# Expert stage of the FFN: second-matmul weights split over two DMA queues, and gate one-hots cut into parts and interleaved with the first expert slots

A Trainium2 kernel in raw Bass, reviewed for correctness before it was run.

## The reference

~~~python
import numpy as np
import jax
import jax.numpy as jnp
def _softmax(x, axis=-1):
    return jax.nn.softmax(x, axis=axis)
def _gelu(x):
    return jax.nn.gelu(x, approximate=True)
def _silu(x):
    return jax.nn.silu(x)
def _sigmoid(x):
    return jax.nn.sigmoid(x)
def _layernorm(x, axis=-1, eps=1e-05):
    m = jnp.mean(x, axis=axis, keepdims=True)
    v = jnp.var(x, axis=axis, keepdims=True)
    return (x - m) / jnp.sqrt(v + eps)
def _scatter_add(tgt, idx, src, axis=0):
    return tgt.at[idx].add(src)
def _segment_sum(src, seg, n):
    return jax.ops.segment_sum(src, seg, n)
kernel_name = 'mk_gnn_ffn_d1_gnn_r16_6a6ccc'
def setup_inputs(seed: int=0):
    np.random.seed(seed)
    _w = jnp.asarray
    def _rec_inputs():
        import jax
        import jax.numpy as jnp
        _gk = jax.random.key(seed)
        x = -0.000364 + 1 * jax.random.normal(jax.random.fold_in(_gk, 1), (3125, 768), jnp.float32)
        src = jax.random.randint(jax.random.fold_in(_gk, 2), (50000,), 0, 3125, jnp.int32)
        dst = jax.random.randint(jax.random.fold_in(_gk, 3), (50000,), 0, 3125, jnp.int32)
        _o = jnp.argsort(dst, stable=True)
        src = src[_o]
        dst = dst[_o]
        return (x, src, dst)
    x, src, dst = _rec_inputs()
    def _L0_gnn_setup():
        import jax, jax.numpy as jnp
        import numpy as np
        N_NODES = 1250
        N_EDGES = 6250
        D_IN = 768
        NEG_SLOPE = 0.2
        def _gat_layer(x, W, attn_l, attn_r, bias, src, dst, num_heads, head_dim, use_elu):
            N = x.shape[0]
            z = (x @ W).reshape(N, num_heads, head_dim)
            el = jnp.sum(z * attn_l, axis=-1)
            er = jnp.sum(z * attn_r, axis=-1)
            e = jax.nn.leaky_relu(el[src] + er[dst], NEG_SLOPE)
            m = jax.ops.segment_max(e, dst, num_segments=N)
            ex = jnp.exp(e - m[dst])
            denom = jax.ops.segment_sum(ex, dst, num_segments=N)
            alpha = ex / denom[dst]
            msg = alpha[:, :, None] * z[src]
            out = jax.ops.segment_sum(msg, dst, num_segments=N)
            out = out + z
            out = out + bias.reshape(1, num_heads, head_dim)
            if use_elu:
                out = jax.nn.elu(out)
            return out.reshape(N, num_heads * head_dim)
        key = jax.random.key(seed)
        ks = jax.random.split(key, 16)
        node_features = jax.random.normal(ks[0], (N_NODES, D_IN), dtype=jnp.float32)
        src = jax.random.randint(ks[1], (N_EDGES,), 0, N_NODES)
        dst = jax.random.randint(ks[2], (N_EDGES,), 0, N_NODES)
        s = 1.0 / np.sqrt(D_IN)
        inp = {'node_features': node_features, 'src': src, 'dst': dst}
        heads = [(12, 64), (12, 64), (1, 768)]
        for i, (H, D) in enumerate(heads):
            inp[f'W{i}'] = jax.random.normal(ks[3 + 4 * i], (D_IN, H * D), dtype=jnp.float32) * s
            inp[f'al{i}'] = jax.random.normal(ks[4 + 4 * i], (H, D), dtype=jnp.float32) * s
            inp[f'ar{i}'] = jax.random.normal(ks[5 + 4 * i], (H, D), dtype=jnp.float32) * s
            inp[f'b{i}'] = jnp.zeros((H * D,), dtype=jnp.float32)
        return inp
    _L0_gnn_all = _L0_gnn_setup()
    _L0_gnn_in = {k: v for k, v in _L0_gnn_all.items() if k in ('W0', 'al0', 'ar0', 'b0', 'W1', 'al1', 'ar1', 'b1', 'W2', 'al2', 'ar2', 'b2')}
    del _L0_gnn_all
    def _L0_ffn_setup():
        import jax, jax.numpy as jnp
        import numpy as np
        B, S, H, F, E, TOP_K = (4, 128, 768, 192, 8, 2)
        key = jax.random.key(seed)
        ks = jax.random.split(key, 6)
        x = jax.random.normal(ks[0], (B, S, H), dtype=jnp.float32)
        Wr = jax.random.normal(ks[1], (E, H), dtype=jnp.float32) * 0.02
        Wi = jax.random.normal(ks[2], (E, F, H), dtype=jnp.float32) * 0.02
        bi = jnp.zeros((E, F), dtype=jnp.float32)
        Wo = jax.random.normal(ks[3], (E, H, F), dtype=jnp.float32) * 0.02
        bo = jnp.zeros((E, H), dtype=jnp.float32)
        return {'x': x, 'Wr': Wr, 'Wi': Wi, 'bi': bi, 'Wo': Wo, 'bo': bo}
    _L0_ffn_all = _L0_ffn_setup()
    _L0_ffn_in = {k: v for k, v in _L0_ffn_all.items() if k in ('Wr', 'Wi', 'bi', 'Wo', 'bo')}
    del _L0_ffn_all
    return {'x': x, 'src': src, 'dst': dst, 'L0_gnn_W0': _L0_gnn_in['W0'], 'L0_gnn_al0': _L0_gnn_in['al0'], 'L0_gnn_ar0': _L0_gnn_in['ar0'], 'L0_gnn_b0': _L0_gnn_in['b0'], 'L0_gnn_W1': _L0_gnn_in['W1'], 'L0_gnn_al1': _L0_gnn_in['al1'], 'L0_gnn_ar1': _L0_gnn_in['ar1'], 'L0_gnn_b1': _L0_gnn_in['b1'], 'L0_gnn_W2': _L0_gnn_in['W2'], 'L0_gnn_al2': _L0_gnn_in['al2'], 'L0_gnn_ar2': _L0_gnn_in['ar2'], 'L0_gnn_b2': _L0_gnn_in['b2'], 'L0_ffn_Wr': _L0_ffn_in['Wr'], 'L0_ffn_Wi': _L0_ffn_in['Wi'], 'L0_ffn_bi': _L0_ffn_in['bi'], 'L0_ffn_Wo': _L0_ffn_in['Wo'], 'L0_ffn_bo': _L0_ffn_in['bo']}
def reference(x, src, dst, L0_gnn_W0, L0_gnn_al0, L0_gnn_ar0, L0_gnn_b0, L0_gnn_W1, L0_gnn_al1, L0_gnn_ar1, L0_gnn_b1, L0_gnn_W2, L0_gnn_al2, L0_gnn_ar2, L0_gnn_b2, L0_ffn_Wr, L0_ffn_Wi, L0_ffn_bi, L0_ffn_Wo, L0_ffn_bo):
    import jax
    import jax.numpy as jnp
    def _L0_gnn_ref(node_features, W0, al0, ar0, b0, W1, al1, ar1, b1, W2, al2, ar2, b2, src, dst):
        import jax, jax.numpy as jnp
        import numpy as np
        N_NODES = 1250
        N_EDGES = 6250
        D_IN = 768
        NEG_SLOPE = 0.2
        def _gat_layer(x, W, attn_l, attn_r, bias, src, dst, num_heads, head_dim, use_elu):
            N = x.shape[0]
            z = (x @ W).reshape(N, num_heads, head_dim)
            el = jnp.sum(z * attn_l, axis=-1)
            er = jnp.sum(z * attn_r, axis=-1)
            e = jax.nn.leaky_relu(el[src] + er[dst], NEG_SLOPE)
            m = jax.ops.segment_max(e, dst, num_segments=N)
            ex = jnp.exp(e - m[dst])
            denom = jax.ops.segment_sum(ex, dst, num_segments=N)
            alpha = ex / denom[dst]
            msg = alpha[:, :, None] * z[src]
            out = jax.ops.segment_sum(msg, dst, num_segments=N)
            out = out + z
            out = out + bias.reshape(1, num_heads, head_dim)
            if use_elu:
                out = jax.nn.elu(out)
            return out.reshape(N, num_heads * head_dim)
        x = _gat_layer(node_features, W0, al0, ar0, b0, src, dst, 12, 64, True)
        x = _gat_layer(x, W1, al1, ar1, b1, src, dst, 12, 64, True)
        x = _gat_layer(x, W2, al2, ar2, b2, src, dst, 1, 768, False)
        return x
    def _L0_ffn_ref(x, Wr, Wi, bi, Wo, bo):
        import jax, jax.numpy as jnp
        import numpy as np
        B, S, H, F, E, TOP_K = (4, 128, 768, 192, 8, 2)
        xf = x.reshape(-1, x.shape[-1])
        router_logits = jnp.einsum('th,eh->te', xf, Wr)
        topk_vals, topk_idx = jax.lax.top_k(router_logits, TOP_K)
        routing_weights = jax.nn.softmax(topk_vals, axis=-1)
        h = jnp.einsum('th,efh->etf', xf, Wi) + bi[:, None, :]
        h = jax.nn.gelu(h, approximate=False)
        expert_out = jnp.einsum('etf,ehf->eth', h, Wo) + bo[:, None, :]
        expert_out = jnp.transpose(expert_out, (1, 0, 2))
        gathered = jnp.take_along_axis(expert_out, topk_idx[:, :, None], axis=1)
        out = jnp.einsum('tk,tkh->th', routing_weights, gathered)
        return out.reshape(x.shape)
    x = x + _L0_gnn_ref(_layernorm(x, axis=-1), L0_gnn_W0, L0_gnn_al0, L0_gnn_ar0, L0_gnn_b0, L0_gnn_W1, L0_gnn_al1, L0_gnn_ar1, L0_gnn_b1, L0_gnn_W2, L0_gnn_al2, L0_gnn_ar2, L0_gnn_b2, src, dst)
    x = x + _L0_ffn_ref(_layernorm(x, axis=-1)[None], L0_ffn_Wr, L0_ffn_Wi, L0_ffn_bi, L0_ffn_Wo, L0_ffn_bo)[0]
    return x
_drawn_inputs = setup_inputs
def setup_inputs(seed=0):
    import zlib
    import numpy as np
    out = dict(_drawn_inputs(seed))
    spreads = {'L0_gnn_b0': (0.0, 0.1),
     'L0_gnn_b1': (0.0, 0.1),
     'L0_gnn_b2': (0.0, 0.1),
     'L0_ffn_bi': (0.0, 0.8),
     'L0_ffn_bo': (0.0, 0.1)}
    factors = {'L0_gnn_ar0': 5.005, 'L0_gnn_ar1': 6.214}
    for name, (base, spread) in spreads.items():
        noise = np.random.default_rng([zlib.crc32(name.encode()), seed]).standard_normal(out[name].shape)
        drawn = base * np.exp(spread * noise) if base else spread * noise
        out[name] = jnp.asarray(drawn.astype(out[name].dtype))
    for name, factor in factors.items():
        out[name] = (out[name] * factor).astype(out[name].dtype)
    return out
~~~

## The kernel before

This version passed the check below.

Parts that the change does not touch are left out, as marked.

~~~python
from contextlib import ExitStack
import concourse.bass as bass
from concourse import mybir
F32 = mybir.dt.float32
F32R = mybir.dt.float32r
BF16 = mybir.dt.bfloat16
I32 = mybir.dt.int32
U32 = mybir.dt.uint32
U8 = mybir.dt.uint8
ALU = mybir.AluOpType
ACT = mybir.ActivationFunctionType
AX_X = mybir.AxisListType.X
P = 128
N, D = 3125, 768
NE = 50000
NB = -(-N // P)
NPAD = NB * P
LAST = N - (NB - 1) * P
KC = D // P
ET = -(-NE // P)
HEADS = (12, 12, 1)
HMAX = max(HEADS)
G = 5
NBUF = 4
IN_ARENA = 3
ER_LEAD = 3
LOW = 256
FREE = 3
U = G * NBUF
VISITS = ET + NB - 1
V = -(-VISITS // G) * G
NG = V // G
NI = -(-NG // NBUF)
LAST_GROUPS = NG - (NI - 1) * NBUF
ROW = D + HMAX
PITCH = -(-(D + 2 * HMAX) // 64) * 64
SLOT = D + 2 * HMAX
HALF = D // 2
SPLIT = ((2, 7, 12, 17), (2, 7, 12, 17), (2, 7, 12, 17))
RING = 6
EX, FF = 8, 192
F = EX * FF
FH = FF // 2
TOP = 2
LN_IN, LN_ADD, LN_OUT = 5, 5, 3
HELD = 12
NS = (TOP * N + EX * (P - 1)) // P
AHEAD_X = 4
EARLY = 16
K_ORDER = (1, 2, 3, 4, 5, 0)
NO_NODE = -1.0
SLOPE = 0.2
EPS = 1e-5
class Chain:
    def __init__(self, eng, sem):
        self.eng, self.sem, self.base, self.turns = eng, sem, 0, 0
    def link(self, instruction):
# ... lines 58 to 62 left out
    def follow(self):
        self.eng.wait_ge(self.sem, self.base + self.turns)
    def enter(self, turn, per):
        self.start, self.per, self.turns = self.base, per, turn * per
# ... lines 67 to 79 left out
def gnn_ffn(nc, x, edges, gnn, ffn, out):
    with ExitStack() as ctx:
        def sb(name, shape, dt=F32):
            return ctx.enter_context(nc.sbuf_tensor(name, shape, dt))
        def sem(name):
            return ctx.enter_context(nc.semaphore(name))
        table = [nc.dram_tensor(f"table{l}", (NPAD, PITCH), F32, kind="Internal").ap()
                 for l, h in enumerate(HEADS)]
        normed = nc.dram_tensor("normed", (NPAD, D), F32, kind="Internal").ap()
        local = nc.dram_tensor("local", (V, P), U8, kind="Internal").ap()
        mixed = [nc.dram_tensor(f"mixed{l}", (NPAD, D), F32, kind="Internal").ap() for l in range(3)]
        PS = ctx.enter_context(nc.psum_tensor("PS", [P, 8, 512], F32))
        with nc.sbuf_tensor("arena_h", [P, 2 * IN_ARENA * G * SLOT], BF16) as arena_h:
            pass
        arena = sb("arena", [P, IN_ARENA * G * SLOT])
        with nc.sbuf_tensor("W_rest_r", [P, 3, KC, D + 2 * HMAX], F32R) as W_rest_r:
            pass
        W = sb("W", [P, 3, KC, D + 2 * HMAX])
        with nc.sbuf_tensor("parts", [P, RING, 2, ROW], F32R) as parts:
            with nc.sbuf_tensor("S_weighted", [P, NBUF, G, P], F32) as S_weighted:
                pass
        with nc.sbuf_tensor("iota_i", [P, V], I32) as iota_i:
            pass
        with nc.sbuf_tensor("xT_rest", [P, 2, D], F32R) as xT_rest:
            with nc.sbuf_tensor("local_rows", [P, 4 * P], BF16) as local_rows:
                below = EX * 2 * 2 * HALF - KC * (D + 2 * HMAX) - 2 * D - 2 * P
                with nc.sbuf_tensor("below_W", [P, below], F32) as below_W:
                    with nc.sbuf_tensor("W_lead", [P, KC, D + 2 * HMAX], F32R) as W_lead:
# ... lines 108 to 113 left out
        W_REST = 3 * KC * (D + 2 * HMAX) - KC * F
# ... lines 115 to 142 left out
        with nc.sbuf_tensor("place_first", [P, TOP, EARLY, P], BF16) as place_first:
            pass
        S = sb("S", [P, NBUF, G, P], F32R)
        with nc.sbuf_tensor("local_b", [P, NBUF, G * P], U8) as local_b:
            with nc.sbuf_tensor("ST_b", [P, NBUF, G * P], BF16) as ST_b:
                pass
        ST = sb("ST", [P, NBUF, G, P])
        with nc.sbuf_tensor("place_last", [P, TOP, NB - EARLY, P], BF16) as place_last:
# ... lines 151 to 166 left out
        in0, in1, in2, xr, xT, x2 = (lambda q, j=j: rows_buf(j, q) for j in range(6))
        s_const = sem("s_const"); s_cload = sem("s_cload"); s_dst = sem("s_dst")
        s_prep = sem("s_prep"); s_cnt = sem("s_cnt"); s_tk = sem("s_tk"); s_tki = sem("s_tki")
        s_rows_k = sem("s_rows_k"); s_rows_f = sem("s_rows_f"); s_turned = sem("s_turned"); s_tables = sem("s_tables")
# ... lines 171 to 186 left out
        s_dl = sem("s_dl"); s_local = sem("s_local"); s_lb = [sem(f"s_lb{j}") for j in range(NBUF // 2)]
        s_S = sem("s_S"); s_apart = sem("s_apart"); s_ST = sem("s_ST"); s_er = sem("s_er"); s_pre = sem("s_pre")
        s_exp = sem("s_exp"); s_msg = sem("s_msg"); s_agg = sem("s_agg"); s_acc_free = [sem(f"s_acc_free{l}") for l in range(3)]
        s_sums = sem("s_sums"); s_sums_st = sem("s_sums_st")
        s_router = sem("s_router"); s_summed = sem("s_summed"); s_turnable = sem("s_turnable")
        s_ln_in = [sem(f"s_ln_in{j}") for j in range(LN_IN)]; s_bound = sem("s_bound")
        s_lg = sem("s_lg"); s_kept = [sem(f"s_kept{j}") for j in range(LN_OUT)]
        s_kept_x2 = [sem(f"s_kept_x2{j}") for j in range(LN_IN)]
        s_d = sem("s_d"); s_e = sem("s_e"); s_pairs = sem("s_pairs"); s_ranks = sem("s_ranks")
        s_onehots = sem("s_onehots"); s_slotted = sem("s_slotted"); s_numbered = sem("s_numbered"); s_tokens_p = sem("s_tokens_p"); s_routed = sem("s_routed")
        s_xg = [sem(f"s_xg{n}") for n in range(AHEAD_X)]; s_xgTp = sem("s_xgTp"); s_xgT = sem("s_xgT")
        s_up = sem("s_up"); s_gelu = sem("s_gelu"); s_hTp = sem("s_hTp"); s_hT = sem("s_hT"); s_down = sem("s_down")
        s_bi = sem("s_bi"); s_biased = sem("s_biased")
        s_y = sem("s_y"); s_added = [sem("s_added0"), sem("s_added1")]
        s_spare = sem("s_spare"); s_gated = sem("s_gated"); s_gates_p = sem("s_gates_p"); s_gates = sem("s_gates")
        s_dve = sem("s_dve"); s_acts = sem("s_acts"); s_pool = sem("s_pool"); s_den = sem("s_den"); s_tick_act = sem("s_tick_act"); s_tick_dve = sem("s_tick_dve")
        flat_PS = PS[:, :, :].rearrange("p b n -> p (b n)")
        AHEAD = U
        def sweep_nodes(eng, stages, chain=None, per=0, count=NB, rolled=True, start=0):
            def steps(i, ts):
                for t in ts:
                    for stage, lead in stages:
                        if i is not None or 0 <= t + lead < count:
                            stage(Block(t + lead, i))
            if not rolled:
                steps(None, range(-max(lead for _, lead in stages), count - min(lead for _, lead in stages)))
                return
            steps(None, range(start - max(lead for _, lead in stages), 2))
            trips = (count - 4) // 2
            with eng.Fori(1, 1 + trips) as i:
                if chain:
                    chain.enter(i - 1, per)
# ... lines 219 to 221 left out
            steps(None, range(2 + 2 * trips, count - min(lead for _, lead in stages)))
        def free_again(eng, b, sem, l):
            if b.reuse:
                eng.wait_ge(sem, b.n + (NB * l - 1))
        def W_low(l, k):
            return W_rest_r[:, l, k, 0:z_width(l)]
# ... lines 228 to 302 left out
        sizes = dict.fromkeys(("lg", "pairs", "upto", "other", "rank"), NB * EX)
        sizes |= dict.fromkeys(("one", "t"), TOP * NB * EX)
        sizes |= dict.fromkeys(("best", "v0", "v1", "d", "e"), NB)
        sizes |= dict.fromkeys(("place", "slot", "whole", "whole_i", "gates", "low_gates"), TOP * NB)
        sizes |= dict.fromkeys(("rising", "slots", "last_slot", "first_slot", "slots_i", "base"), EX)
        sizes |= dict.fromkeys(("expert", "number", "row", "spare", "spare_number"), NS)
# ... lines 309 to 315 left out
        def by_choice(name):
            return routing(name).rearrange("p (j m) -> p j m", j=TOP)
        def at_place(j, b):
            return place_first[:, j, b, :] if b < EARLY else place_last[:, j, b - EARLY, :]
        def at_slot():
            return arena_h[:, 8 * D:8 * D + TOP * NB * NS].rearrange("p (j b s) -> p j b s", j=TOP, b=NB)
        def numbers():
            at = 8 * D + TOP * NB * NS
            return arena_h[:, at:at + 2 * TOP * NB * NS].rearrange("p (w j b s) -> p w j b s", w=2, j=TOP, b=NB)
        def at_gate():
            at = 8 * D + 3 * TOP * NB * NS
            return arena_h[:, at:at + 3 * TOP * NB * NS].rearrange("p (w j b s) -> p w j b s", w=3, j=TOP, b=NB)
        def gate_parts():
            return erp[:, 0:3 * TOP * NB].rearrange("p (w j b) -> p w j b", w=3, j=TOP)
        def logits_turned(b):
            return ST[0:EX, b % 2, 0, :]
        def logits_bank(b):
            return 7 if b < EARLY else 6
        def expert_buf(at, size):
            at += 4 * D + TOP * NB * NS // 2
            return arena[:, at:at + size]
        def xT_lead(q):
            return S[:, :, :, :].rearrange("p a b c -> p (a b c)")[:, q * D:(q + 1) * D]
        def vectors(l, j):
            return ((sums[:, :], bias[:, :])[j], in1(j), in2(j))[l]
        def token_rows(n):
            return arena[:, n % AHEAD_X * D:(n % AHEAD_X + 1) * D]
        def token_xT(q):
            return expert_buf(q * D, D)
        def h_rows(q):
            return expert_buf(2 * D + q * FF, FF)
        def hT(q):
            return expert_buf(2 * D + 2 * FF + q * 2 * P, 2 * P)
        def erm_flat(l):
            return erm[:, :, :].rearrange("p b h -> p (b h)")[:, 0:NB * 2 * HEADS[l]]
        block = ctx.enter_context(nc.Block())
        @block.sync
        def _(sp):
            sp.wait_ge(s_const, 3)
            whole = NE // P
            for c in range(4):
                n = min(P, whole - c * P)
                sp.dma_start(tile_ends()[0:n, 2 * c:2 * c + 2], edges[c * P:c * P + n, 2 * P - 2:2 * P]).then_inc(s_dst, 16)
            for l, h in enumerate(HEADS):
                used = D + (2 * h if h > 1 else h)
                sp.dma_start(table[l][0:N, used:PITCH], x[:, used - D:PITCH - D]).then_inc(s_filled, 16)
                sp.dma_start(table[l][N:NPAD, used:PITCH], x[0:NPAD - N, used - D:PITCH - D]).then_inc(s_filled, 16)
            def load(l):
# ... lines 364 to 406 left out
            def load_sums(b):
                sp.wait_ge(s_sums_st, 16 * (NB * 2 + b + 2))
                if b >= LN_IN:
                    sp.wait_ge(*ln_stored(s_kept_x2, b - LN_IN, LN_IN))
                    sp.wait_ge(s_turnable, b - LN_IN + 1)
                sp.dma_start(ln_sum(b), mixed[2][b * P:(b + 1) * P, :]).then_inc(s_ln_in[b % LN_IN], 16)
            def load_kept(b):
# ... lines 414 to 421 left out
            for b in range(early):
                load_kept(b)
            for b in range(early, NB):
                load_kept(b)
                if b < NB - HELD:
                    load_sums(b)
            sp.wait_ge(s_turnable, NB)
            for b in range(NB - LN_IN, NB):
                sp.wait_ge(*ln_stored(s_kept_x2, b, LN_IN))
            sp.dma_start(WiT, ffn["Wi"]).then_inc(s_cload, 16)
            sp.dma_start(bi_rows, ffn["bi"].rearrange("e f -> (e f)").partition_broadcast(P)).then_inc(s_bi, 16)
            sp.dma_start(WoT[FH:FH + 1, :, :, 1, :],
                         ffn["bo"].rearrange("(o e) (c d) -> o e c d", o=1, c=2)).then_inc(s_cload, 16)
            sp.dma_start(WoT[0:FH, :, :, :, :], ffn["Wo"]).then_inc(s_cload, 16)
            for q in range(2):
                sp.wait_ge(s_added[q], 16 * (NS // 2))
        @block.gpsimd
        def _(pool):
            pc = Chain(pool, s_pool)
            nc.gpsimd.memset(tile_ends(), N + P * NB).then_inc(s_const, 3)
            pc.link(nc.gpsimd.memset(ident[:, :], 0.0))
            nc.gpsimd.affine_select(out=ident[:, :], in_=ident[:, :], compare_op=ALU.not_equal, fill=1.0, base=0,
                                    pattern=[[-1, P]], channel_multiplier=1).then_inc(s_const, 1)
            nc.gpsimd.memset(ones[:, :], 1.0).then_inc(s_const, 1)
            nc.gpsimd.memset(zeros[:, :], 0.0).then_inc(s_const, 1)
            nc.gpsimd.memset(zeros_h[:, :], 0.0).then_inc(s_const, 1)
# ... lines 448 to 477 left out
            def keep_rows(b):
                pool.wait_ge(s_turnable, b + 1)
                pool.sem_inc(s_tick)
                nc.gpsimd.dma_start(normed[b * P:(b + 1) * P, :], ln_out(b)).then_inc(s_kept[b % LN_OUT], 16)
# ... lines 482 to 534 left out
        def _(act):
# ... lines 536 to 544 left out
            for l in (1, 2):
                load_heads(l, s_al_next)
                load_weights(l)
            act.dma_start(WrT[:, :], ffn["Wr"]).then_inc(s_router, 16)
            def make_xT(l, banks):
                def xt(b):
# ... lines 551 to 593 left out
            def edge_sweep(l):
                H = HEADS[l]
# ... lines 596 to 646 left out
                def one_hots(g, jj):
# ... lines 648 to 655 left out
                    nc.scalar.activation(S[:, jj, :, :], apart[:, :, :], ACT.Relu, scale=-1.0,
                                         bias=ones[:, 0:1]).then_inc(s_S, 1)
                def body(i, last, first=False):
                    groups = LAST_GROUPS if last else NBUF
                    for jj in range(groups):
                        g = NBUF * i + jj
                        leading(g, i, jj)
                        if not (last and jj == groups - 1):
                            weights(g + 1, (jj + 1) % NBUF)
                        if jj or not first:
                            close_blocks(g - 1)
                        if H > 1 and (not last or jj + 2 < groups):
                            one_hots(g + 2, (jj + 2) % NBUF)
                if H > 1:
# ... lines 670 to 672 left out
                weights(0, 0)
                body(0, False, first=True)
                with act.Fori(1, NI - 1) as i:
                    body(i, False)
# ... lines 677 to 685 left out
            def normalise(b):
# ... lines 687 to 690 left out
                nc.scalar.activation(ln_out(b), ln_sum(b), ACT.Identity, scale=stats[:, b % 2, 15:16],
                                     bias=stats[:, b % 2, 14:15]).then_inc(s_turnable, 1)
            def keep_x2(b):
                act.wait_ge(s_summed, b + 1)
# ... lines 695 to 707 left out
                    act.wait_ge(s_lg, b - 1)
                nc.scalar.activation(logits_turned(b), ln_banks(b)[0:EX, 7 * P:8 * P], ACT.Copy).then_inc(s_lgT_rows, 1)
            for b in range(NB + 4):
                if b >= 4:
                    logits_rows(b - 4)
                if 1 <= b <= NB:
                    normalise(b - 1)
                if b < NB:
                    keep_x2(b)
                    deviation(b)
                if 2 <= b <= NB + 1:
                    turned_rows(b - 2)
            act.wait_ge(s_d, 1)
            nc.scalar.activation(routing("e"), routing("d"), ACT.Exp).then_inc(s_e, 1)
            for j in range(TOP):
                act.wait_ge(s_slotted, j + 1)
                nc.scalar.activation(numbers()[:, 1, j], at_slot()[:, j], ACT.Copy,
                                     scale=routing("own_number")[:, 0:1]).then_inc(s_numbered, 1)
            def gelu(b):
                act.wait_ge(s_biased, b.n + 1)
                nc.scalar.activation(h_rows(b.q), h_rows(b.q), ACT.Gelu).then_inc(s_gelu, 1)
            def copy_xT(b):
                act.wait_ge(s_xgTp, b.n + 1)
                if b.reuse:
                    act.wait_ge(s_up, b.n - 1)
# ... lines 733 to 735 left out
        def _(pe):
# ... lines 737 to 747 left out
            for c in range(4):
                n = min(P, V - c * P)
                last = nc.tensor.matmul(PS[0:n, 1, c:c + 1], entered()[:, c * P:c * P + n], ones[0:NB - 1, 0:1],
                                        start=True, stop=True)
            last.then_inc(s_tk, 1)
            pe.wait_ge(s_rows_f, 1)
            for j in range(2):
                for c in range(4):
                    n = min(P, V - c * P)
                    last = nc.tensor.transpose(PS[:, 2 + j, c * P:c * P + n],
                                               rows_f()[0:n, (2 * c + j) * P:(2 * c + j + 1) * P], ident[0:n, 0:n])
            last.then_inc(s_turned, 1)
            def turn_rows(l, banks):
                def turn(b):
                    pe.wait_ge(s_rows, b.n + (NB * l + 1))
                    free_again(pe, b, s_xT_rest, l)
                    if l and b.fixed and b.n < 2:
                        pe.wait_ge(s_acc_free[l - 1], NB + FREE - 1 + b.n)
                    for k in range(KC):
# ... lines 767 to 770 left out
            def node_sweep(l):
                def product(b, ks):
                    for k in ks:
                        if b.fixed and b.n == 0 and k == K_ORDER[-1]:
                            pe.wait_ge(s_W_rest, KC * (l + 1))
                        rows = [x[:, k * P:(k + 1) * P] for x in (xT_lead(b.q), xT_rest[:, b.q, :])]
                        W_parts = W_lead[:, k, 0:z_width(l)], W_low(l, k)
                        for x_part, W_part in ((0, 0), (0, 1), (1, 0)):
                            start, stop = k == K_ORDER[0] and x_part == W_part, k == K_ORDER[-1] and x_part == 1
                            nc.tensor.matmul(PS[:, 4 + 2 * b.q, :], rows[x_part], W_parts[W_part][:, 0:512],
                                             start=start, stop=stop)
# ... lines 782 to 794 left out
                H = HEADS[l]
# ... lines 796 to 800 left out
            def edge_sweep(l):
                H = HEADS[l]
# ... lines 803 to 866 left out
            def turn(b):
                pe.wait_ge(s_turnable, b + 1)
                if b >= 2:
                    pe.wait_ge(s_xT, NB * 3 + b - 1)
# ... lines 871 to 880 left out
            def logits_back(b):
                pe.wait_ge(s_lgT_rows, b + 1)
                nc.tensor.transpose(PS[:, logits_bank(b), b * EX:(b + 1) * EX], logits_turned(b), ident[0:EX, 0:EX]).then_inc(s_lg, 1)
            def ranks(b0, b1, part):
                pe.wait_ge(s_pairs, part)
                pairs = routing("pairs")[:, b0 * EX:b1 * EX]
                nc.tensor.matmul(PS[:, 5, 256 + b0 * EX:256 + b1 * EX], earlier[:, :], pairs, start=True, stop=True)
# ... lines 888 to 901 left out
                    ranks(0, EARLY, 1)
            ranks(EARLY, NB, 2)
            for j in range(TOP):
                pe.wait_ge(s_onehots, j + 1)
                pe.wait_ge(s_numbered, j + 1)
                for b in range(NB):
                    if b == EARLY:
                        pe.wait_ge(s_late_places, j + 1)
                    o = nc.tensor.matmul(PS[:, 6, 0:2 * NS], at_place(j, b), numbers()[:, :, j, b, :],
                                         start=(j == 0 and b == 0), stop=(j == TOP - 1 and b == NB - 1))
            o.then_inc(s_tokens_p, 1)
            def gates_of(j):
                pe.wait_ge(s_gated, j + 1)
                for b in range(NB):
                    o = nc.tensor.matmul(PS[:, 7, 0:3 * NS], at_place(j, b), at_gate()[:, :, j, b, :],
                                         start=(j == 0 and b == 0), stop=(j == TOP - 1 and b == NB - 1))
                if j == TOP - 1:
                    o.then_inc(s_gates_p, 1)
            pe.wait_ge(s_cload, 16 * 3)
            pe.wait_ge(s_routed, 1)
            pe.wait_ge(s_gates, 1)
            experts = [None, None, None]
            def turn_tokens(b):
                pe.wait_ge(s_xg[b.n % AHEAD_X], 16 * (b.n // AHEAD_X) + 16)
                if b.reuse or b.n:
                    pe.wait_ge(s_xgT, b.n)
                for k in range(KC):
                    o = nc.tensor.transpose(flat_banks(0)[:, k * P:(k + 1) * P], token_rows(b.n)[:, k * P:(k + 1) * P],
                                            ident[:, :])
                o.then_inc(s_xgTp, 1)
            def up(b):
                if b.q == 0:
                    experts[:] = nc.values_load_multi_w_load_instructions(
                        expert_at[0:1, bass.ds(b.turn, 1), 0:3].rearrange("o s j -> o (s j)"),
                        engines=[mybir.EngineType.PE], min_val=0, max_val=EX - 1,
                        skip_runtime_bounds_check_because="a sum of EX comparisons, limited to EX - 1")[1]
                e = experts[1 + b.q]
                to = PS[:, 2, b.q * 256:b.q * 256 + FF]
                pe.wait_ge(s_xgT, b.n + 1)
                if b.n:
                    pe.wait_ge(s_biased, b.n)
                for k in range(KC):
                    o = nc.tensor.matmul(to, token_xT(b.q)[:, k * P:(k + 1) * P], WiT[:, k, bass.ds(e * FF, FF)],
                                         start=(k == 0), stop=(k == KC - 1))
                o.then_inc(s_up, 1)
            def down(b):
                e = experts[1] if b.q == 0 else experts[2] if b.fixed and b.n == NS - 1 else experts[0]
                pe.wait_ge(s_hT, b.n + 1)
                pe.wait_ge(s_y, 3 if b.fixed and b.n == 1 else b.n + 1)
                flat = WoT[:, :, :, :, :].rearrange("p e c j d -> p (e c j d)")
                for c in range(2):
                    for j, rows in ((0, FH), (1, FH + 1)):
                        o = nc.tensor.matmul(PS[:, 4 + 2 * b.q + c, 0:HALF], hT(b.q)[0:rows, j * P:(j + 1) * P],
                                             flat[0:rows, bass.ds(e * (2 * D) + (2 * c + j) * HALF, HALF)],
                                             start=(j == 0), stop=(j == 1))
                o.then_inc(s_down, 1)
            def turn_hidden(b):
                pe.wait_ge(s_gelu, b.n + 1)
                if b.reuse:
                    pe.wait_ge(s_hT, b.n - 1)
                for j in range(2):
                    o = nc.tensor.transpose(PS[0:FH, 3, (2 * b.q + j) * P:(2 * b.q + j + 1) * P],
                                            h_rows(b.q)[:, j * FH:(j + 1) * FH], ident[:, :])
                o.then_inc(s_hTp, 1)
            for t in range(-1, NS + 1):
                for stage, lead in ((up, 0), (turn_tokens, 1), (down, -1), (turn_hidden, 0)):
                    if 0 <= t + lead < NS:
                        stage(Block(t + lead))
                    if stage is up and t in (0, 1):
                        gates_of(t)
        @block.vector
        def _(dve):
            dc = Chain(dve, s_dve)
            link = dc.link
            dve.wait_ge(s_const, 12)
            def augment(l, k, j):
                H = HEADS[l]
                link(nc.vector.tensor_tensor(product, W[:, l, k, 0:D], vectors(l, j), ALU.mult))
                link(nc.vector.tensor_reduce(W[:, l, k, D + j * H:D + (j + 1) * H],
                                             product.rearrange("p (h d) -> p h d", h=H), AX_X, ALU.add))
            product = x2(0)
            def augment_first(ks):
# ... lines 984 to 998 left out
            below = rows_f()[:, 0:(NB - 1) * 4].rearrange("p (b c) -> p b c", c=4)
            link(nc.vector.tensor_tensor(below, ends_f.unsqueeze(1).broadcast_to([P, NB - 1, 4]),
                                         enter.unsqueeze(2).broadcast_to([P, NB - 1, 4]), ALU.is_lt))
            nc.vector.tensor_reduce(tiles_below(), below, AX_X, ALU.add).then_inc(s_prep, 1)
            dve.wait_ge(s_w[0], 16)
# ... lines 1004 to 1081 left out
            def den_flat(l):
                return den[:, :, :].rearrange("p b h -> p (b h)")[:, 0:NB * HEADS[l]]
            def denominators(l, first=0, last=NB):
                some = den_flat(l)[:, first * HEADS[l]:last * HEADS[l]]
                dve.wait_ge(s_den, NB * l + last)
                link(nc.vector.tensor_scalar(some, some, 1.0e-37, None, ALU.max))
                link(nc.vector.reciprocal(some, some))
            def divided(b, u, l):
                H = HEADS[l]
# ... lines 1091 to 1098 left out
            def node_sweep(l):
                H = HEADS[l]
# ... lines 1101 to 1181 left out
                link(nc.vector.tensor_copy(part[1], e3))
                nc.vector.tensor_tensor(part[2], e3, part[1], ALU.subtract).then_inc(s_erm, 1)
            def edge_sweep(l):
                H = HEADS[l]
# ... lines 1186 to 1319 left out
            def summed(b):
# ... lines 1321 to 1329 left out
                if b >= 2:
                    dve.wait_ge(s_turnable, b - 1)
                st = stats[:, b % 2, :]
                nc.vector.bn_stats(st[:, 0:6], u[:, 0:HALF])
# ... lines 1334 to 1350 left out
            def choose(b0, b1, choices):
# ... lines 1352 to 1375 left out
                if b1 == NB:
                    last = one[:, :, n - 1, :]
                    link(ts(last, last, real, None, ALU.mult))
                tt(of_blocks(routing("pairs")), one[:, 0], one[:, 1], ALU.add).then_inc(s_pairs, 1)
                link(tt(routing("d")[:, b0:b1], v[1], v[0], ALU.subtract))
            def places_of_pairs(b0, b1, part):
                w = (b1 - b0) * EX
                cols = slice(b0 * EX, b1 * EX)
                upto, other, base = routing("upto")[:, 0:w], routing("other")[:, 0:w], routing("base")
                dve.wait_ge(s_ranks, part)
                link(nc.vector.tensor_copy(upto, PS[:, 5, cols]))
                if b0:
# ... lines 1388 to 1443 left out
            t = routing("t")[:, 0:EX * EX].rearrange("p (e f) -> p e f", f=EX)
            link(tt(t, not_above, slots.unsqueeze(1).broadcast_to([P, EX, EX]), ALU.mult))
            link(reduce(last_slot, t, AX_X, ALU.add))
            link(tt(first_slot, last_slot, slots, ALU.subtract))
            t = routing("t").rearrange("p (m e) -> p m e", e=EX)
            link(tt(t, routing("one").rearrange("p (m e) -> p m e", e=EX),
                    first_slot.unsqueeze(1).broadcast_to([P, TOP * NB, EX]), ALU.mult))
            link(reduce(routing("slot"), t, AX_X, ALU.add))
            link(tt(routing("slot"), routing("slot"), routing("whole"), ALU.add))
            for b in range(NB - LN_OUT, NB):
                dve.wait_ge(*ln_stored(s_kept, b, LN_OUT))
            for b in range(NB - LN_IN, NB):
                dve.wait_ge(*ln_stored(s_kept_x2, b, LN_IN))
            shape = [P, NB, NS]
            for j in range(TOP):
                tt(at_slot()[:, j], iota_row[:, 0:NS].unsqueeze(1).broadcast_to(shape),
                   by_choice("slot")[:, j].unsqueeze(2).broadcast_to(shape), ALU.is_equal).then_inc(s_slotted, 1)
                dve.wait_ge(s_slotted, j + 1)
                tt(numbers()[:, 0, j], at_slot()[:, j], iota_row[:, 0:NB].unsqueeze(2).broadcast_to(shape),
                   ALU.mult).then_inc(s_onehots, 1)
                one_hot_places(EARLY, NB, place_last, j)
# ... lines 1465 to 1467 left out
            link(ts(number, PS[:, 6, 0:NS], float(P), None, ALU.mult))
            link(tt(number, number, PS[:, 6, NS:2 * NS], ALU.add))
            ts(token_of[:, :], number, -1.0, 0.0, ALU.add, ALU.max).then_inc(s_routed, 1)
            ended = routing("ended")[0:1, :].rearrange("o (s e) -> o s e", e=EX)
            link(tt(ended, iota_row[0:1, 0:NS].unsqueeze(2).broadcast_to([1, NS, EX]),
                    last_slot[0:1, :].unsqueeze(1).broadcast_to([1, NS, EX]), ALU.is_ge))
            expert = routing("expert")[0:1, :]
            link(reduce(expert, ended, AX_X, ALU.add))
            link(ts(expert, expert, float(EX - 1), None, ALU.min))
            link(nc.vector.memset(expert_at[:, :, :], 0))
            link(tt(ended[:, 0:NS - 1, 0], expert[:, 1:NS], expert[:, 0:NS - 1], ALU.not_equal))
            link(ts(turns[0:1, 1:NS], ended[:, 0:NS - 1, 0], 16.0, None, ALU.mult))
            two = expert.rearrange("o (i s) -> o i s", s=2)
            link(nc.vector.tensor_copy(expert_at[0:1, :, 1:3], two))
            link(nc.vector.tensor_copy(expert_at[0:1, 1:NS // 2, 0:1], two[:, 0:NS // 2 - 1, 1:2]))
            link(tt(row, number, routing("spare_number"), ALU.subtract))
            link(nc.vector.scalar_tensor_tensor(out=row, in0=number, scalar=0.0, in1=row, op0=ALU.is_gt, op1=ALU.mult))
            tt(target_of[:, :], row, spare, ALU.add).then_inc(s_gates, 1)
            dve.wait_ge(s_e, 1)
            gates, low_gates = by_choice("gates"), by_choice("low_gates")
            parts_of_gate = [gate_parts()[:, w] for w in range(3)]
            link(ts(gates[:, 1], routing("e"), 1.0, None, ALU.add))
            link(nc.vector.reciprocal(gates[:, 0], gates[:, 1]))
            link(tt(gates[:, 1], routing("e"), gates[:, 0], ALU.mult))
            link(nc.vector.tensor_copy(parts_of_gate[0], gates))
            link(tt(low_gates, gates, parts_of_gate[0], ALU.subtract))
            link(nc.vector.tensor_copy(parts_of_gate[1], low_gates))
            link(tt(parts_of_gate[2], low_gates, parts_of_gate[1], ALU.subtract))
            gates_bank = PS[:, 5, 0:3 * TOP * NB].rearrange("p (w j b) -> p w j b", w=3, j=TOP)
            link(nc.vector.tensor_copy(gates_bank, gate_parts()))
            for j in range(TOP):
                shape = [P, 3, NB, NS]
                tt(at_gate()[:, :, j], at_slot()[:, j].unsqueeze(1).broadcast_to(shape),
                   gates_bank[:, :, j].unsqueeze(3).broadcast_to(shape), ALU.mult).then_inc(s_gated, 1)
            for q in range(2):
                link(nc.vector.memset(hT(q)[FH:FH + 1, :], 1.0))
            def sum_gates():
                dve.wait_ge(s_gates_p, 1)
                link(nc.vector.tensor_copy(gate_of[:, :], PS[:, 7, 0:NS]))
                for w in (1, 2):
                    link(tt(gate_of[:, :], gate_of[:, :], PS[:, 7, w * NS:(w + 1) * NS], ALU.add))
            def copy_y(b):
                if b.fixed and b.n == 0:
                    sum_gates()
                dve.wait_ge(s_down, b.n + 1)
                if b.reuse:
                    dve.wait_ge(s_added[b.q], 16 * b.turn)
                nc.vector.tensor_scalar(zr(b.q, D).rearrange("p (c d) -> p c d", c=2),
                                        PS[:, 4 + 2 * b.q:6 + 2 * b.q, 0:HALF], gate_of[:, bass.ds(b.n, 1)], None,
                                        ALU.mult).then_inc(s_y, 1)
            def copy_hT(b):
                dve.wait_ge(s_hTp, b.n + 1)
                if b.reuse:
                    dve.wait_ge(s_down, b.n - 1)
                nc.vector.tensor_copy(hT(b.q)[0:FH, :], PS[0:FH, 3, 2 * b.q * P:(2 * b.q + 2) * P]).then_inc(s_hT, 1)
            owners = [None, None]
            def add_bias(b):
                if b.q == 0:
                    owners[:] = nc.values_load_multi_w_load_instructions(
                        expert_at[0:1, bass.ds(b.turn, 1), 1:3].rearrange("o s j -> o (s j)"),
                        engines=[mybir.EngineType.DVE], min_val=0, max_val=EX - 1,
                        skip_runtime_bounds_check_because="a sum of EX comparisons, limited to EX - 1")[1]
                dve.wait_ge(s_up, b.n + 1)
                if b.reuse:
                    dve.wait_ge(s_hTp, b.n - 1)
                nc.vector.tensor_tensor(h_rows(b.q), PS[:, 2, b.q * 256:b.q * 256 + FF], bi_rows[:, bass.ds(owners[b.q] * FF, FF)],
                                        ALU.add).then_inc(s_biased, 1)
            dve.wait_ge(s_bi, 16)
            sweep_nodes(dve, [(add_bias, 0), (copy_y, -1), (copy_hT, 0)], count=NS)
_INS = ["x", "edges"] + [f"L0_gnn_{n}{i}" for i in range(3) for n in ("W", "al", "ar", "b")] + [
    f"L0_ffn_{n}" for n in ("Wr", "Wi", "bi", "Wo", "bo")]
def kernel(**inputs):
    import numpy as _np
    import concourse.bacc as _bacc
    from concourse.bass_utils import run_bass_kernel_spmd as _run
    nc = _bacc.Bacc("TRN2", target_bir_lowering=False, num_devices=1)
    arrays, args = {}, {}
    def laid_out(name):
        if name == "edges":
            a = _np.empty((2, ET * P), _np.int32)
# ... lines 1548 to 1556 left out
        if name == "L0_ffn_Wo":
            a = a.reshape(EX, 2, HALF, 2, FH).transpose(4, 0, 1, 3, 2)
        return _np.ascontiguousarray(a)
    for name in _INS:
        a = laid_out(name)
        arrays[f"in_{name}"] = a
        args[name] = nc.dram_tensor(f"in_{name}", a.shape, mybir.dt.from_np(a.dtype), kind="ExternalInput").ap()
    out = nc.dram_tensor("out_0", (NPAD + 2 * P, D), F32, kind="ExternalOutput").ap()
    gnn = [{n: args[f"L0_gnn_{n}{i}"] for n in ("W", "al", "ar", "b")} for i in range(3)]
    ffn = {n: args[f"L0_ffn_{n}"] for n in ("Wr", "Wi", "bi", "Wo", "bo")}
    gnn_ffn(nc, args["x"], args["edges"], gnn, ffn, out)
    r = _run(nc, [arrays], core_ids=[0])
    return r.results[0]["out_0"][0:N]
~~~

## The change

The change shortens the run-up to the expert sweep. The down-projection weights load per expert, half from the ACT queue after its whole layernorm loop and half from SP, and PE waits for them only at the first `down` instead of before the sweep. The gate one-hots are built one bf16 part at a time. The three parts of the second choice fall between the first bias adds and the hidden-copy on DVE, and PE's second gate accumulation moves behind `down(0)`. The PSUM copy of the gates moves from bank 5 to bank 6, because `down(0)` now writes banks 4 and 5 while it is still read.

~~~diff
--- before.py
+++ after.py
@@ -195,9 +195,9 @@
         s_d = sem("s_d"); s_e = sem("s_e"); s_pairs = sem("s_pairs"); s_ranks = sem("s_ranks")
         s_onehots = sem("s_onehots"); s_slotted = sem("s_slotted"); s_numbered = sem("s_numbered"); s_tokens_p = sem("s_tokens_p"); s_routed = sem("s_routed")
         s_xg = [sem(f"s_xg{n}") for n in range(AHEAD_X)]; s_xgTp = sem("s_xgTp"); s_xgT = sem("s_xgT")
         s_up = sem("s_up"); s_gelu = sem("s_gelu"); s_hTp = sem("s_hTp"); s_hT = sem("s_hT"); s_down = sem("s_down")
-        s_bi = sem("s_bi"); s_biased = sem("s_biased")
+        s_bi = sem("s_bi"); s_down_w = sem("s_down_w"); s_biased = sem("s_biased")
         s_y = sem("s_y"); s_added = [sem("s_added0"), sem("s_added1")]
         s_spare = sem("s_spare"); s_gated = sem("s_gated"); s_gates_p = sem("s_gates_p"); s_gates = sem("s_gates")
         s_dve = sem("s_dve"); s_acts = sem("s_acts"); s_pool = sem("s_pool"); s_den = sem("s_den"); s_tick_act = sem("s_tick_act"); s_tick_dve = sem("s_tick_dve")
         flat_PS = PS[:, :, :].rearrange("p b n -> p (b n)")
@@ -347,8 +347,11 @@
         def hT(q):
             return expert_buf(2 * D + 2 * FF + q * 2 * P, 2 * P)
         def erm_flat(l):
             return erm[:, :, :].rearrange("p b h -> p (b h)")[:, 0:NB * 2 * HEADS[l]]
+        def load_down(eng, first, last):
+            for e in range(first, last):
+                eng.dma_start(WoT[0:FH, e, :, :, :], ffn["Wo"][:, e, :, :, :]).then_inc(s_down_w, 16)
         block = ctx.enter_context(nc.Block())
         @block.sync
         def _(sp):
             sp.wait_ge(s_const, 3)
@@ -430,10 +433,10 @@
                 sp.wait_ge(*ln_stored(s_kept_x2, b, LN_IN))
             sp.dma_start(WiT, ffn["Wi"]).then_inc(s_cload, 16)
             sp.dma_start(bi_rows, ffn["bi"].rearrange("e f -> (e f)").partition_broadcast(P)).then_inc(s_bi, 16)
             sp.dma_start(WoT[FH:FH + 1, :, :, 1, :],
-                         ffn["bo"].rearrange("(o e) (c d) -> o e c d", o=1, c=2)).then_inc(s_cload, 16)
-            sp.dma_start(WoT[0:FH, :, :, :, :], ffn["Wo"]).then_inc(s_cload, 16)
+                         ffn["bo"].rearrange("(o e) (c d) -> o e c d", o=1, c=2)).then_inc(s_down_w, 16)
+            load_down(sp, EX // 2, EX)
             for q in range(2):
                 sp.wait_ge(s_added[q], 16 * (NS // 2))
         @block.gpsimd
         def _(pool):
@@ -716,8 +719,10 @@
                     keep_x2(b)
                     deviation(b)
                 if 2 <= b <= NB + 1:
                     turned_rows(b - 2)
+            act.wait_ge(s_turnable, NB)
+            load_down(act, 0, EX // 2)
             act.wait_ge(s_d, 1)
             nc.scalar.activation(routing("e"), routing("d"), ACT.Exp).then_inc(s_e, 1)
             for j in range(TOP):
                 act.wait_ge(s_slotted, j + 1)
@@ -910,15 +915,15 @@
                     o = nc.tensor.matmul(PS[:, 6, 0:2 * NS], at_place(j, b), numbers()[:, :, j, b, :],
                                          start=(j == 0 and b == 0), stop=(j == TOP - 1 and b == NB - 1))
             o.then_inc(s_tokens_p, 1)
             def gates_of(j):
-                pe.wait_ge(s_gated, j + 1)
+                pe.wait_ge(s_gated, 3 * (j + 1))
                 for b in range(NB):
                     o = nc.tensor.matmul(PS[:, 7, 0:3 * NS], at_place(j, b), at_gate()[:, :, j, b, :],
                                          start=(j == 0 and b == 0), stop=(j == TOP - 1 and b == NB - 1))
                 if j == TOP - 1:
                     o.then_inc(s_gates_p, 1)
-            pe.wait_ge(s_cload, 16 * 3)
+            pe.wait_ge(s_cload, 16)
             pe.wait_ge(s_routed, 1)
             pe.wait_ge(s_gates, 1)
             experts = [None, None, None]
             def turn_tokens(b):
@@ -945,8 +950,10 @@
                                          start=(k == 0), stop=(k == KC - 1))
                 o.then_inc(s_up, 1)
             def down(b):
                 e = experts[1] if b.q == 0 else experts[2] if b.fixed and b.n == NS - 1 else experts[0]
+                if b.fixed and b.n == 0:
+                    pe.wait_ge(s_down_w, 16 * (1 + EX))
                 pe.wait_ge(s_hT, b.n + 1)
                 pe.wait_ge(s_y, 3 if b.fixed and b.n == 1 else b.n + 1)
                 flat = WoT[:, :, :, :, :].rearrange("p e c j d -> p (e c j d)")
                 for c in range(2):
@@ -966,10 +973,12 @@
             for t in range(-1, NS + 1):
                 for stage, lead in ((up, 0), (turn_tokens, 1), (down, -1), (turn_hidden, 0)):
                     if 0 <= t + lead < NS:
                         stage(Block(t + lead))
-                    if stage is up and t in (0, 1):
-                        gates_of(t)
+                    if stage is up and t == 0:
+                        gates_of(0)
+                    if stage is down and t == 1:
+                        gates_of(1)
         @block.vector
         def _(dve):
             dc = Chain(dve, s_dve)
             link = dc.link
@@ -1492,14 +1501,16 @@
             link(nc.vector.tensor_copy(parts_of_gate[0], gates))
             link(tt(low_gates, gates, parts_of_gate[0], ALU.subtract))
             link(nc.vector.tensor_copy(parts_of_gate[1], low_gates))
             link(tt(parts_of_gate[2], low_gates, parts_of_gate[1], ALU.subtract))
-            gates_bank = PS[:, 5, 0:3 * TOP * NB].rearrange("p (w j b) -> p w j b", w=3, j=TOP)
+            gates_bank = PS[:, 6, 0:3 * TOP * NB].rearrange("p (w j b) -> p w j b", w=3, j=TOP)
             link(nc.vector.tensor_copy(gates_bank, gate_parts()))
-            for j in range(TOP):
-                shape = [P, 3, NB, NS]
-                tt(at_gate()[:, :, j], at_slot()[:, j].unsqueeze(1).broadcast_to(shape),
-                   gates_bank[:, :, j].unsqueeze(3).broadcast_to(shape), ALU.mult).then_inc(s_gated, 1)
+            def gates_at(j, part):
+                shape = [P, NB, NS]
+                tt(at_gate()[:, part, j], at_slot()[:, j], gates_bank[:, part, j].unsqueeze(2).broadcast_to(shape),
+                   ALU.mult).then_inc(s_gated, 1)
+            for part in range(3):
+                gates_at(0, part)
             for q in range(2):
                 link(nc.vector.memset(hT(q)[FH:FH + 1, :], 1.0))
             def sum_gates():
                 dve.wait_ge(s_gates_p, 1)
@@ -1519,8 +1530,10 @@
                 dve.wait_ge(s_hTp, b.n + 1)
                 if b.reuse:
                     dve.wait_ge(s_down, b.n - 1)
                 nc.vector.tensor_copy(hT(b.q)[0:FH, :], PS[0:FH, 3, 2 * b.q * P:(2 * b.q + 2) * P]).then_inc(s_hT, 1)
+                if b.fixed and b.n == 0:
+                    gates_at(1, 1)
             owners = [None, None]
             def add_bias(b):
                 if b.q == 0:
                     owners[:] = nc.values_load_multi_w_load_instructions(
@@ -1531,8 +1544,10 @@
                 if b.reuse:
                     dve.wait_ge(s_hTp, b.n - 1)
                 nc.vector.tensor_tensor(h_rows(b.q), PS[:, 2, b.q * 256:b.q * 256 + FF], bi_rows[:, bass.ds(owners[b.q] * FF, FF)],
                                         ALU.add).then_inc(s_biased, 1)
+                if b.fixed and b.n < 2:
+                    gates_at(1, 2 * b.n)
             dve.wait_ge(s_bi, 16)
             sweep_nodes(dve, [(add_bias, 0), (copy_y, -1), (copy_hT, 0)], count=NS)
 _INS = ["x", "edges"] + [f"L0_gnn_{n}{i}" for i in range(3) for n in ("W", "al", "ar", "b")] + [
     f"L0_ffn_{n}" for n in ("Wr", "Wi", "bi", "Wo", "bo")]
~~~

## The check

The check is the build for the chip, then a run in the instruction-level simulator with its race detector on. The run must end, and the outputs must be finite and agree with the reference within bounds. The ways it can end:

A. it passes
B. a data race: two accesses to the same memory (SBUF, PSUM or DRAM) that nothing orders, a PSUM bank conflict among them
C. a semaphore race: a wait that different increments can meet, or an increment or clear that is not ordered with a wait and can change what the wait sees
D. deadlock or hang: instructions wait on each other for ever, whether the build finds the cycle, the simulator stops, or the run times out
E. NaN or inf turns up in an output or on the way
F. wrong values: finite, but they differ from the reference by more than the check allows
G. a read of memory that was never written or still holds another tile's data, or an access out of bounds
H. the build refuses the kernel: no space, an operand or instruction that the hardware rules do not allow, or a check of the builder such as low-precision accumulation
I. the chip stops the program with an error

## The review, before the run

**Early load of `WoT` (least trust).** SP waits for `s_turnable` at NB and for the last five `s_kept_x2` stores. ACT waits only for `act.wait_ge(s_turnable, NB)` before `load_down(act, 0, EX // 2)`. This is safe only if no x2 store still reads bytes under `WoT[0:96, 0:4]`.
- `WoT` holds 8\*4\*384 = 12288 words. The `below` arithmetic makes `xT_rest`, `local_rows`, `below_W` and `W_lead` fill exactly that space. `parts` (9360 words) and `S_weighted` (2560) are scoped at the same point after `W`.
- ACT's half is words 0..6143, so it lies over `parts`, `xT_rest`, `local_rows` and most of `below_W`.
- The last HELD = 12 sums take 12\*768 = 9216 words, exactly KC\*F, the size of `WiT`. They are kept while the last edge sweep still uses `parts`, so they most likely lie in the dead `W`. That explains why SP's `WiT` load needs `s_kept_x2`.
- DVE waits for `s_kept` and `s_kept_x2` before writing `at_slot`, which suggests that the layernorm rings lie in `arena`.
- ACT issues after its whole layernorm loop, including `logits_rows(24)`. PE, DVE and ACT uses of `parts` and `xT_rest` are therefore behind it.
- The views are partly left out, so some doubt remains.

**Weight semaphores.** `s_down_w` gets 16 for `bo`, 4\*16 from SP and 4\*16 from ACT, 144 in all. PE waits for `16 * (1 + EX)` = 144, so only the full set meets it. `s_cload` keeps one DMA (`WiT`) and the wait is now 16. Row 96 (`bo`) and rows 0..95 are disjoint. PE's loop uses `Block(t + lead)` unrolled, so the `b.fixed and b.n == 0` wait is emitted once, ahead of every read of `WoT`.

**`s_gated` counts.** Three increments come before the sweep and three inside it. PE waits for 3, then 6. DVE's unrolled steps before the rolled loop are t = 0 and 1: `add_bias(0)` gives part 0, `copy_hT(0)` part 1 and `add_bias(1)` part 2. All three blocks are fixed, and the rolled loop adds none.

**Deadlock.**
- PE at t = 1 runs `up(1)`, `turn_tokens(2)`, `down(0)`, `gates_of(1)`, `turn_hidden(1)`.
- The last gate part needs `s_up` >= 2, which `up(1)` gives.
- `down(0)` needs `s_hT` >= 1 from `copy_hT(0)`, which DVE runs at t = 0.
- `copy_y(0)` waits for `s_gates_p`, and neither `down(0)` nor `gates_of(1)` waits for `copy_y(0)`. There is no cycle.

**Bank 6.**
- Its earlier content, the token numbers, is read by linked DVE instructions before `tensor_copy(gates_bank, ...)`, which is linked too.
- The next PE writer is `down(1)`, on banks 6 and 7. It waits for `s_y` >= 3. `down(0)` must pass at 1 before any `copy_y`, and the n + 1 pattern implies two earlier increments, so 3 means `copy_y(0)` is done.
- `copy_y(0)` follows `sum_gates`, `s_gates_p`, `gates_of(1)` and `s_gated` = 6, so every read of bank 6 is over. DVE also runs those reads ahead of `copy_y(0)` in program order.
- Meanwhile PE writes banks 0 to 5 and 7 only. Leaving the copy in bank 5 would have collided with `down(0)`.

**Bank 7.** The gate group stays open across `down(0)`. That opens groups in banks 4 and 5 only, and the Trainium skill's PSUM page says a starting matmul clears written-bits only in its own bank.

**SBUF lifetimes.** NS = 56, so TOP\*NB\*NS = 2800 bf16. `at_slot` starts at 8\*D, just past the four `token_rows`. `expert_buf` starts after it and takes 4864 of the 5600 elements of `numbers`. `at_gate` starts at 8\*D + 8400 and ends at 22944 of 23760. Neither `at_slot` nor `at_gate` is overwritten while used late.

**Shapes and numerics.** Each product is [P, 25, 56], one SBUF and one PSUM input, with the same values as before. `ffn["Wo"][:, e]` matches `WoT[0:FH, e]` as [96, 2, 2, 384].

Chances: A 82, B 9, C 2, D 2, E 0.5, F 2, G 1, H 1, I 0.5.

Forecast: A.

## The result

The version passed the check. It also gave the right result on a Trainium2 chip.

## Which parts matter

Each of these was run through the same check:

- the change without its part at lines 720 to 914 (from `act.wait_ge(s_d, 1)`) of the kernel before: failed with a data race ("RaceCondition: Single-core race (core 0) / READ(arena_h) without proper synchronization with prior op WRITE(arena_h) which is DVE instruction #4010, but this READ is only synchronized with DVE instructions through #4009. / Prior Instruction I-72424 : DVE TensorTensor out=[dt.bfloat16@arena_h_set+17344:[[23760, 128], [1, 1400]]] in=[dt.bfloat16@arena_h_set+6144:[[23760, 128], [1, 1400]], dt.float32@PS_set+3122:[[4096, 128], [1, 25], [0, 56]]] op=AluOpType.mult  update:S[s_gated]++1")

## Why

**Gate parts against PE's reads.** This is the place a run decides. `gates_of(j)` reads `at_gate()[:, :, j, b, :]`, all three parts of choice j, so PE must wait for three increments per choice: `pe.wait_ge(s_gated, 3 * (j + 1))`.

The run without the part at lines 720 to 914 has the old `j + 1` there and fails with a race. The trace can be decoded:
- `at_gate` starts at 8·768 + 3·2800 = 14544, so offset 17344 is 2800 further on: part 1, choice 0.
- The PSUM operand at 3122 is bank 6 (3072) plus 50: part 1, choice 0 again.
- The read is ordered only through #4009, and the write it races with is #4010.

That fits `gates_of(0)` passing at `s_gated` = 1 with only part 0 written.

In the full version three increments come before the sweep. `add_bias(0)`, `copy_hT(0)` and `add_bias(1)` add three more, guarded by `b.fixed`. The waits of 3 and 6 are therefore exact.

**Progress.** At t = 1 PE runs `up(1)`, `turn_tokens(2)`, `down(0)`, `gates_of(1)`, `turn_hidden(1)`. DVE's last gate part follows `add_bias(1)`, which needs `s_up` at 2 from `up(1)`. `down(0)` needs `s_hT` at 1 from `copy_hT(0)`, which DVE runs at t = 0. `copy_y(0)` comes later on DVE and waits for `s_gates_p`, so there is no cycle.

**Bank of the gate copy.** `down(0)` writes columns 0 to 383 of banks 4 and 5. It needs `copy_hT(0)` but not `gates_at(1, 1)` or `gates_at(1, 2)`, which come after it on DVE. In bank 5 the 150 gate columns could have been overwritten while those two still had to read them (not run). In bank 6 the next PE writer is `down(1)`. PE has already passed `s_gated` at 6 in `gates_of(1)`, so every bank-6 read has finished. The unchanged wait `3 if b.fixed and b.n == 1` also covers bank 7, which `sum_gates` reads before `copy_y(0)`.

**SBUF lifetimes.** Choice 1 of `at_slot` is now read during the sweep. Both choices of `at_slot` together occupy 6144 to 8944 in bf16 elements, choice 1 from 7544. `expert_buf` starts at 8944 and its buffers end at 13808, before `at_gate` at 14544. The token rows end at 6144.

**Weight loads.** `s_down_w` gets 16 for `bo`, 64 from SP and 64 from ACT. PE waits for `16 * (1 + EX)` = 144 before `down(0)`, so only the full set meets it, in whatever order the two queues finish. `s_cload` keeps only `WiT`, and its wait falls to 16; left at 48 it would never be met by the increments shown (not run). The cut-out at lines 720 to 914 also spans the place of ACT's `load_down`. If that was removed too, `s_down_w` would stop at 80 and PE would hang at `down(0)`, but the race was reported first.

**Not settled.** No run isolates ACT's early load. In code it stands after ACT's whole layernorm loop and after `act.wait_ge(s_turnable, NB)`. The added lines do not wait for the `s_kept_x2` stores that SP waits for. The full version passed with the race detector on, so no unordered overlap was reported. The memory views that would prove it are only partly printed. The two earlier `s_y` increments implied by the waits are likewise inferred.

## On a chip

A correct chip run is reported, but one correct result does not exercise every order in which the ACT and SP loads may land. The DMA page of the Trainium skill says those queues share the same 16 engines and that issuing from both saves only issue time. No timing is reported, so neither the pass nor the chip run shows that the split is faster.

## The review in hindsight

The forecast was right. The deciding step was counting `s_gated` against the sweep's unrolled trips: "Three increments come before the sweep and three inside it. PE waits for 3, then 6." The run with a part left out confirms that the new count is needed, since the old wait produced a race on part 1 of choice 0.

The bank-6 argument took a detour through an inferred starting value of `s_y`. The shown lines close it alone, because `gates_of(1)` precedes `down(1)` on PE and waits for `s_gated` at 6.

The review put least trust in ACT's early `WoT` load and kept 9 per cent for a race. That was fair, as its safety rested on inferred placement, and no run isolates it.

## What to carry to other kernels

When one producer instruction is cut into several that bump the same semaphore, recount every consumer's threshold against all the increments that must come before it; here `j + 1` became `3 * (j + 1)`, and the run with the old threshold raced on the second piece. When pieces move into a software pipeline, list which unrolled trips emit them and which PSUM banks other stages may write before the last piece has read its operands. When loads in flight together on two queues share a semaphore, wait only for the full sum, because a partial count does not say which bytes have landed.
